# Final batch of the feed-forward: moving the last weight chunk's hi/lo split earlier on ScalarE and VectorE, and reordering the closing down-projection matmuls

A Trainium2 kernel in raw Bass, reviewed for correctness before it was run.

## The reference

~~~python
import numpy as np
import jax
import jax.numpy as jnp
def _softmax(x, axis=-1):
    return jax.nn.softmax(x, axis=axis)
def _gelu(x):
    return jax.nn.gelu(x, approximate=True)
def _silu(x):
    return jax.nn.silu(x)
def _sigmoid(x):
    return jax.nn.sigmoid(x)
def _layernorm(x, axis=-1, eps=1e-05):
    m = jnp.mean(x, axis=axis, keepdims=True)
    v = jnp.var(x, axis=axis, keepdims=True)
    return (x - m) / jnp.sqrt(v + eps)
def _scatter_add(tgt, idx, src, axis=0):
    return tgt.at[idx].add(src)
def _segment_sum(src, seg, n):
    return jax.ops.segment_sum(src, seg, n)
kernel_name = 'mk_decoder_postln_d1_seqx_r2_14f615'
def setup_inputs(seed: int=0):
    np.random.seed(seed)
    _w = jnp.asarray
    def _rec_inputs():
        import jax
        import jax.numpy as jnp
        _rk = jax.random.key(seed)
        x = -0.000125 + 0.9999 * jax.random.normal(jax.random.fold_in(_rk, 1), (16, 512, 512), jnp.float32)
        _lenS = 512 - jax.random.randint(jax.random.fold_in(_rk, 7), (16,), 0, max(1, 512 // 4) + 1, jnp.int32)
        _lenS2 = 512 - jax.random.randint(jax.random.fold_in(_rk, 8), (16,), 0, max(1, 512 // 4) + 1, jnp.int32)
        _ctx_1024P = jax.random.normal(jax.random.fold_in(_rk, 11), (16, 16, 512), jnp.float32)
        _ctx_1024c = jax.random.dirichlet(jax.random.fold_in(_rk, 511), 0.3 * jnp.ones((16,), jnp.float32), (16, 512))
        _ctx_1024t = jnp.einsum('bsk,bkd->bsd', _ctx_1024c, _ctx_1024P)
        _ctx_1024t = _ctx_1024t * jax.lax.rsqrt(jnp.mean(jnp.square(_ctx_1024t)) + 1e-12) * 0.953939
        ctx_1024 = -1.52775e-05 + 0.999936 * (_ctx_1024t + 0.3 * jax.random.normal(jax.random.fold_in(_rk, 611), (16, 512, 512), jnp.float32))
        return (x, ctx_1024)
    x, ctx_1024 = _rec_inputs()
    def _L0_attn_setup():
        import jax, jax.numpy as jnp
        import numpy as np
        N_EMBD = 512
        N_HEAD = 16
        HEAD_SIZE = N_EMBD // N_HEAD
        B, T = (8, 2048)
        EPS = 0.001
        key = jax.random.key(seed)
        k1, k2, k3 = jax.random.split(key, 3)
        x = jax.random.normal(k1, (B, T, N_EMBD), dtype=jnp.float32)
        Wqkv = jax.random.normal(k2, (3 * N_EMBD, N_EMBD), dtype=jnp.float32) * 0.02
        bqkv = jnp.zeros((3 * N_EMBD,), dtype=jnp.float32)
        Wproj = jax.random.normal(k3, (N_EMBD, N_EMBD), dtype=jnp.float32) * 0.02
        bproj = jnp.zeros((N_EMBD,), dtype=jnp.float32)
        scale = jnp.asarray(1.0 / np.sqrt(HEAD_SIZE), dtype=jnp.float32)
        return {'x': x, 'Wqkv': Wqkv, 'bqkv': bqkv, 'Wproj': Wproj, 'bproj': bproj, 'scale': scale}
    _L0_attn_all = _L0_attn_setup()
    _L0_attn_in = {k: v for k, v in _L0_attn_all.items() if k in ('Wqkv', 'bqkv', 'Wproj', 'bproj', 'scale')}
    del _L0_attn_all
    def _L0_xattn_setup():
        import jax, jax.numpy as jnp
        import numpy as np
        N_HEADS = 4
        IN_FEATURES = 512
        def _channel_attention(qm, km, vm, scale):
            b, n, c = qm.shape
            d = c // N_HEADS
            qh = qm.reshape(b, n, N_HEADS, d).transpose(0, 2, 3, 1)
            kh = km.reshape(b, n, N_HEADS, d).transpose(0, 2, 3, 1)
            vh = vm.reshape(b, n, N_HEADS, d).transpose(0, 2, 3, 1)
            scores = jnp.einsum('bhdn,bhen->bhde', qh, kh) * scale
            attn = jax.nn.softmax(scores, axis=-1)
            out = jnp.einsum('bhde,bhen->bhdn', attn, vh)
            return out.transpose(0, 3, 1, 2).reshape(b, n, c)
        key = jax.random.key(seed)
        ks = jax.random.split(key, 20)
        B, HW, C = (2, 8192, 512)
        inp = {'q': jax.random.normal(ks[0], (B, HW, C), dtype=jnp.float32), 'k': jax.random.normal(ks[1], (B, HW, C), dtype=jnp.float32), 'v': jax.random.normal(ks[2], (B, HW, C), dtype=jnp.float32)}
        names = ['wqg', 'bqg', 'wkg', 'bkg', 'wvg', 'bvg', 'wql', 'bql', 'wkl', 'bkl', 'wvl', 'bvl', 'wp', 'bp']
        for i, n in enumerate(names):
            inp[n] = jax.random.normal(ks[3 + i], (C,), dtype=jnp.float32)
        return inp
    _L0_xattn_all = _L0_xattn_setup()
    _L0_xattn_in = {k: v for k, v in _L0_xattn_all.items() if k in ('wqg', 'bqg', 'wkg', 'bkg', 'wvg', 'bvg', 'wql', 'bql', 'wkl', 'bkl', 'wvl', 'bvl', 'wp', 'bp')}
    del _L0_xattn_all
    def _L0_ffn_setup():
        import jax, jax.numpy as jnp
        import numpy as np
        D_MODEL = 512
        D_FF = 2048
        NUM_EXPERTS = 8
        B, N = (16, 512)
        key = jax.random.key(seed)
        ks = jax.random.split(key, 7)
        s_in = 1.0 / np.sqrt(D_MODEL)
        s_ff = 1.0 / np.sqrt(D_FF)
        return {'x': jax.random.normal(ks[0], (B, N, D_MODEL), dtype=jnp.float32), 'Wr': jax.random.uniform(ks[1], (D_MODEL, NUM_EXPERTS), jnp.float32, -s_in, s_in), 'br': jax.random.uniform(ks[2], (NUM_EXPERTS,), jnp.float32, -s_in, s_in), 'W1': jax.random.uniform(ks[3], (NUM_EXPERTS, D_MODEL, D_FF), jnp.float32, -s_in, s_in), 'b1': jax.random.uniform(ks[4], (NUM_EXPERTS, D_FF), jnp.float32, -s_in, s_in), 'W2': jax.random.uniform(ks[5], (NUM_EXPERTS, D_FF, D_MODEL), jnp.float32, -s_ff, s_ff), 'b2': jax.random.uniform(ks[6], (NUM_EXPERTS, D_MODEL), jnp.float32, -s_ff, s_ff)}
    _L0_ffn_all = _L0_ffn_setup()
    _L0_ffn_in = {k: v for k, v in _L0_ffn_all.items() if k in ('Wr', 'br', 'W1', 'b1', 'W2', 'b2')}
    del _L0_ffn_all
    return {'x': x, 'ctx_1024': ctx_1024, 'L0_attn_Wqkv': _L0_attn_in['Wqkv'], 'L0_attn_bqkv': _L0_attn_in['bqkv'], 'L0_attn_Wproj': _L0_attn_in['Wproj'], 'L0_attn_bproj': _L0_attn_in['bproj'], 'L0_attn_scale': _L0_attn_in['scale'], 'L0_xattn_wqg': _L0_xattn_in['wqg'], 'L0_xattn_bqg': _L0_xattn_in['bqg'], 'L0_xattn_wkg': _L0_xattn_in['wkg'], 'L0_xattn_bkg': _L0_xattn_in['bkg'], 'L0_xattn_wvg': _L0_xattn_in['wvg'], 'L0_xattn_bvg': _L0_xattn_in['bvg'], 'L0_xattn_wql': _L0_xattn_in['wql'], 'L0_xattn_bql': _L0_xattn_in['bql'], 'L0_xattn_wkl': _L0_xattn_in['wkl'], 'L0_xattn_bkl': _L0_xattn_in['bkl'], 'L0_xattn_wvl': _L0_xattn_in['wvl'], 'L0_xattn_bvl': _L0_xattn_in['bvl'], 'L0_xattn_wp': _L0_xattn_in['wp'], 'L0_xattn_bp': _L0_xattn_in['bp'], 'L0_ffn_Wr': _L0_ffn_in['Wr'], 'L0_ffn_br': _L0_ffn_in['br'], 'L0_ffn_W1': _L0_ffn_in['W1'], 'L0_ffn_b1': _L0_ffn_in['b1'], 'L0_ffn_W2': _L0_ffn_in['W2'], 'L0_ffn_b2': _L0_ffn_in['b2']}
def reference(x, ctx_1024, L0_attn_Wqkv, L0_attn_bqkv, L0_attn_Wproj, L0_attn_bproj, L0_attn_scale, L0_xattn_wqg, L0_xattn_bqg, L0_xattn_wkg, L0_xattn_bkg, L0_xattn_wvg, L0_xattn_bvg, L0_xattn_wql, L0_xattn_bql, L0_xattn_wkl, L0_xattn_bkl, L0_xattn_wvl, L0_xattn_bvl, L0_xattn_wp, L0_xattn_bp, L0_ffn_Wr, L0_ffn_br, L0_ffn_W1, L0_ffn_b1, L0_ffn_W2, L0_ffn_b2):
    import jax
    import jax.numpy as jnp
    def _L0_attn_ref(x, Wqkv, bqkv, Wproj, bproj, scale):
        import jax, jax.numpy as jnp
        import numpy as np
        N_EMBD = 512
        N_HEAD = 16
        HEAD_SIZE = N_EMBD // N_HEAD
        B, T = (8, 2048)
        EPS = 0.001
        Bsz, Tlen, C = x.shape
        H, D = (N_HEAD, HEAD_SIZE)
        qkv = jnp.einsum('btc,ec->bte', x, Wqkv) + bqkv
        q, k, v = jnp.split(qkv, 3, axis=-1)
        q = q.reshape(Bsz, Tlen, H, D) * scale
        k = k.reshape(Bsz, Tlen, H, D) * scale
        v = v.reshape(Bsz, Tlen, H, D)
        q = jax.nn.elu(q) + 1.0
        k = jax.nn.elu(k) + 1.0
        kv = k * v
        k_cumsum = jnp.cumsum(k, axis=1)
        kv_cumsum = jnp.cumsum(kv, axis=1)
        denom = jnp.einsum('bthd,bthd->bth', q, k_cumsum)
        denom = jnp.clip(denom, EPS, None)[..., None]
        y = q * kv_cumsum / denom
        y = y.reshape(Bsz, Tlen, C)
        return jnp.einsum('btc,ec->bte', y, Wproj) + bproj
    def _L0_xattn_ref(q, k, v, wqg, bqg, wkg, bkg, wvg, bvg, wql, bql, wkl, bkl, wvl, bvl, wp, bp):
        import jax, jax.numpy as jnp
        import numpy as np
        N_HEADS = 4
        IN_FEATURES = 512
        def _channel_attention(qm, km, vm, scale):
            b, n, c = qm.shape
            d = c // N_HEADS
            qh = qm.reshape(b, n, N_HEADS, d).transpose(0, 2, 3, 1)
            kh = km.reshape(b, n, N_HEADS, d).transpose(0, 2, 3, 1)
            vh = vm.reshape(b, n, N_HEADS, d).transpose(0, 2, 3, 1)
            scores = jnp.einsum('bhdn,bhen->bhde', qh, kh) * scale
            attn = jax.nn.softmax(scores, axis=-1)
            out = jnp.einsum('bhde,bhen->bhdn', attn, vh)
            return out.transpose(0, 3, 1, 2).reshape(b, n, c)
        scale = IN_FEATURES ** (-0.5)
        att_global = _channel_attention(q * wqg + bqg, k * wkg + bkg, v * wvg + bvg, scale)
        att_local = _channel_attention(q * wql + bql, k * wkl + bkl, v * wvl + bvl, scale)
        att = att_global + att_local
        return 2.0 * att * wp + bp
    def _L0_ffn_ref(x, Wr, br, W1, b1, W2, b2):
        import jax, jax.numpy as jnp
        import numpy as np
        D_MODEL = 512
        D_FF = 2048
        NUM_EXPERTS = 8
        B, N = (16, 512)
        scores = jnp.einsum('bh,he->be', x.mean(axis=1), Wr) + br
        top1 = jnp.argmax(scores, axis=-1)
        w1 = W1[top1]
        c1 = b1[top1]
        w2 = W2[top1]
        c2 = b2[top1]
        h = jax.nn.relu(jnp.einsum('bnh,bhf->bnf', x, w1) + c1[:, None, :])
        out = jnp.einsum('bnf,bfh->bnh', h, w2) + c2[:, None, :]
        return out
    x = _layernorm(x + _L0_attn_ref(x, L0_attn_Wqkv, L0_attn_bqkv, L0_attn_Wproj, L0_attn_bproj, L0_attn_scale), axis=-1)
    x = _layernorm(x + _L0_xattn_ref(x, ctx_1024, ctx_1024, L0_xattn_wqg, L0_xattn_bqg, L0_xattn_wkg, L0_xattn_bkg, L0_xattn_wvg, L0_xattn_bvg, L0_xattn_wql, L0_xattn_bql, L0_xattn_wkl, L0_xattn_bkl, L0_xattn_wvl, L0_xattn_bvl, L0_xattn_wp, L0_xattn_bp), axis=-1)
    x = _layernorm(x + _L0_ffn_ref(x, L0_ffn_Wr, L0_ffn_br, L0_ffn_W1, L0_ffn_b1, L0_ffn_W2, L0_ffn_b2), axis=-1)
    return x
_drawn_inputs = setup_inputs
def setup_inputs(seed=0):
    import zlib
    import numpy as np
    out = dict(_drawn_inputs(seed))
    spreads = {'L0_attn_bqkv': (0.0, 0.8), 'L0_attn_bproj': (0.0, 0.1)}
    factors = {'L0_attn_Wqkv': 8.0, 'L0_attn_Wproj': 8.0, 'L0_ffn_b1': 5.453, 'L0_ffn_b2': 4.437}
    for name, (base, spread) in spreads.items():
        noise = np.random.default_rng([zlib.crc32(name.encode()), seed]).standard_normal(out[name].shape)
        drawn = base * np.exp(spread * noise) if base else spread * noise
        out[name] = jnp.asarray(drawn.astype(out[name].dtype))
    for name, factor in factors.items():
        out[name] = (out[name] * factor).astype(out[name].dtype)
    return out
~~~

## The kernel before

This version passed the check below.

Parts that the change does not touch are left out, as marked.

~~~python
import numpy as np
import concourse.bass as bass
from concourse import mybir
from contextlib import ExitStack
F32 = mybir.dt.float32
F32R = mybir.dt.float32r
U32 = mybir.dt.uint32
ALU = mybir.AluOpType
ACT = mybir.ActivationFunctionType
AX = mybir.AxisListType
P = 128
NB = 16
T = 512
C = 512
CC = C // P
TT = T // P
HD = 32
NH = C // HD
XH = 4
DFF = 2048
FC = DFF // P
NE = 8
SEG = P // TT
SUM = 32
EPS_DEN = 0.001
EPS_LN = 1e-05
XSCALE = float(C) ** -0.5
HALVES = 2 * FC
JOBS = 3 * CC
NQ = 3
NR = 2
NW = 4
NX = 3
LAST = FC - 4
# ... lines 35 to 41 left out
def at(i, h, slot):
    return next((b for b in range(max(i - 3, 0), min(i + 2, NB)) if slot[b] == HALVES * (i - b) + h), None)
def step(i, h):
    for b in range(max(i - 3, 0), min(i + 2, NB)):
        n = HALVES * (i - b) + h - int(FFN[b])
# ... lines 47 to 49 left out
JOB = [plan(*p) for p in ((0, 0, -12, -1), (1, 2, -9, 0), (2, 3, -3, 1), (4, 5, -1, 3), (5, 6, 1, 4), (6, 7, 2, 5), (10, 11, 4, 9), (11, 12, 6, 10), (12, 13, 7, 11), (14, 15, 8, 11), (15, 16, 10, 14), (16, 17, 12, 15))]
SPLIT_1 = plan(-1, 14)
LOAD_X = plan(17)
LOAD_CTXT = plan(18)
LOAD_XT = plan(20)
LOAD_CTX = plan(25, 23, 23)
DEN = plan(19, 17)
RALL = plan(20, 18)
SPREAD = plan(21, 20)
HIGH = plan(22, 20, 21)
LOW = plan(23, 21)
PROJECT = plan(25, 23)
CTX_SUM = plan(26, 24)
SPLIT_X = plan(29, 27)
NORM_1 = plan(31, 29)
GRAM = plan(33)
SCORES = plan(34)
CTX_ROW = plan(35)
X_SUM = plan(36)
EXPS = plan(39)
WEIGH = plan(40, 40, 41)
TURN = plan(43, 44, 44)
CONST = plan(44, 46, 45)
ATTEND = plan(45, 46, 46)
NORM_2 = plan(51, 52, 52)
MEAN = plan(54, 56, 55)
ROUTE = plan(56, 57, 57)
CHOOSE = plan(57, 58, 56)
FFN = plan(64, 62)
def build(nc, d, out):
    wq_dram = nc.dram_tensor("wq_scratch", [JOBS, P, 2 * CC * P], F32, kind="Internal").ap()
    with ExitStack() as ctx:
        def sb(name, shape, dt=F32):
            return ctx.enter_context(nc.sbuf_tensor(name, shape, dt))
        def sem(name):
            return ctx.enter_context(nc.semaphore(name))
# ... lines 86 to 100 left out
        X = [sb(f"x{n}", [P, TT, C]) for n in range(NX)]
# ... lines 102 to 107 left out
        WKG, BKG, WKL, BKL, WVG, BVG, WVL, BVL = range(8)
# ... lines 109 to 118 left out
        WQG, BQG, WQL, BQL, WP, BP = range(6)
# ... lines 120 to 137 left out
        M0, M1, M2, H_PS = (ctx.enter_context(nc.psum_tensor(n, [P, 512], F32)) for n in ("m0", "m1", "m2", "h_ps"))
        acc = [ctx.enter_context(nc.psum_tensor(f"acc{t}", [P, C], F32)) for t in range(TT)]
        AB = [M0, M1]
# ... lines 141 to 144 left out
        TR_BANK = [M2, M0, M1, M2]
# ... lines 146 to 187 left out
        JOB_MM = (k_mm, v_mm, q_mm)
# ... lines 189 to 203 left out
        def up_bank(b, f):
            return (H_PS, M0, M1, M2)[f - LAST] if b == NB - 1 and f >= LAST else H_PS
        def h_part(usual, last, b, f):
            return last[:, f - LAST, :] if b == NB - 1 and f >= LAST else usual[:, f % 2, :]
        block = ctx.enter_context(nc.Block())
        MADE = 12 + 5 * TT
# ... lines 210 to 212 left out
        def _(sp):
# ... lines 214 to 242 left out
            for i in range(NB + 3):
                for h in range(HALVES):
# ... lines 245 to 292 left out
                    if (g := step(i, h + 5)) is not None:
                        if g >= NR:
                            sp.wait_ge(wlo_done, g - NR + 1)
                        sp.dma_start(raw[:, g % NR, :],
                                     d["w12"][bass.ds(expert, 1), g % FC].rearrange("a p n -> p (a n)")).then_inc(we_in[g % NR], 16)
            sp.wait_ge(stored, 16 * (NB - 1 + TT))
        @block.gpsimd
        def _(pool):
# ... lines 301 to 309 left out
            for s in range(TT):
                rows_s = slice(s * SEG, s * SEG + SEG)
                part = head_mask[rows_s]
                masks += [(part, ALU.is_ge, 0.0, -C + HD - 1, [[-P, CC], [-1, P]], HD),
# ... lines 314 to 316 left out
                          (low_rows[rows_s, :], ALU.is_ge, -1.0, NH - 1, [[0, 1]], -1)]
            for n, (m, op, fill, base, pattern, step_p) in enumerate(masks):
                pool.wait_ge(made, 9 + n)
                pool.affine_select(out=m, in_=m, compare_op=op, fill=fill, base=base, pattern=pattern,
# ... lines 321 to 359 left out
            def mix(i, h):
# ... lines 361 to 376 left out
                if (z := at(i, h, FFN + 43)) is not None:
                    if z < NB - 1:
                        rstd_of(2, z)
                    else:
                        for t in range(TT):
                            rstd_of_tile(t)
# ... lines 383 to 409 left out
        def _(act):
# ... lines 411 to 413 left out
            def feature(a, cc, n):
                mm, done, col = ((k_mm, ek_done, CC + cc), (q_mm, eq_done, cc))[n]
                act.wait_ge(mm, CC * a + cc + 1)
                if n == 0:
                    if (due := upto(a, CC, cc)) is not None:
                        act.wait_ge(q_done, due)
                else:
                    act.wait_ge(k_done, CC * a + cc + 1)
                ps = bank(a, 3 * cc + 2 * n)
                act.activation(e_f[:, :], ps[:, :], ACT.Exp, bias=sb_qkv[:, col:col + 1], scale=scale[:, 0:1]).then_inc(done, 1)
                act.activation(r_f[:, :], ps[:, :], ACT.Relu, bias=sb_qkv[:, col:col + 1], scale=scale[:, 0:1]).then_inc(done, 1)
            def split_x(a):
# ... lines 426 to 428 left out
                for n in range(2):
                    act.activation(xT_hi[:, 2 * n:2 * n + 2, :], xT_raw[:, 2 * n:2 * n + 2, :], ACT.Copy).then_inc(xhi_done, 1)
            def normalise(n, b):
                x = X[b % NX]
                for t in range(TT):
                    if n == 2 and b == NB - 1:
                        act.wait_ge(shift_done[n], b + t + 1)
                    elif t == 0:
# ... lines 437 to 449 left out
            def split_x2(b, j):
                act.wait_ge(tr_mm, CC * b + j + 1)
                if (due := upto(b - 1, FC, FC)) is not None:
                    act.wait_ge(up_mm, due)
                act.activation(x2T_hi[:, j, :], TR_BANK[j][:, :], ACT.Copy).then_inc(x2hi_done, 1)
            def split_w(g):
                act.wait_ge(we_in[g % NR], 16 * (g // NR) + 16)
                if g >= NW:
                    act.wait_ge(down_mm, g - NW + 1)
                elif g == 0:
                    act.wait_ge(q_mm, 2 * CC)
                    for n in range(NQ):
                        act.wait_ge(wq_st[n], 16 * CC)
                act.activation(we_hi[:, g % NW, :], raw[:, g % NR, :], ACT.Copy).then_inc(whi_done, 1)
            def hidden(b, f):
                n = FC * b + f
                act.wait_ge(up_mm, n + 1)
                if f == 0:
                    act.wait_ge(b1_in[b % 2], 16 * (b // 2) + 16)
                if n >= 2:
                    act.wait_ge(hlo_done, n - 1)
                act.activation(hid[:, f % 2, :], up_bank(b, f)[:, :], ACT.Relu, bias=b1[:, b % 2, f:f + 1]).then_inc(h_done, 1)
                act.wait_ge(h_done, n + 1)
                if b == NB - 1 and f >= LAST:
                    act.wait_ge(proj_mm, NB * TT)
                elif n >= 2:
                    act.wait_ge(down_mm, n - 1)
                act.activation(h_part(h_hi, xT_hi, b, f), hid[:, f % 2, :], ACT.Copy).then_inc(hhi_done, 1)
            def mix(i, h):
                if (b := at(i, h, FFN)) is not None:
                    split_x2(b, 3)
                for j, slot in enumerate(JOB):
                    if (a := at(i, h, slot)) is not None:
                        if a == 0 and 1 <= j <= JOBS - NQ:
                            split_job(j + NQ - 1)
                        if j % 3 != 1:
# ... lines 486 to 528 left out
                        act.activation(rden_all[rows_s, s * P:s * P + P], rden[rows_s, :], ACT.Copy).then_inc(rall_done, 1)
                for n in range(2):
                    if (a := at(i, h, HIGH + n)) is not None:
                        high_part(a, 2 * n)
                        high_part(a, 2 * n + 1)
                if (a := at(i, h, CTX_SUM)) is not None:
                    act.wait_ge(ctxT_in, 16 * a + 16)
                    if (due := upto(a - 1, 1, 1)) is not None:
                        act.wait_ge(diag_done, due)
                    if (due := upto(a - 1, TT, TT)) is not None:
                        act.wait_ge(x1c_done, due)
                    for hd in range(XH):
                        if (due := upto(a, XH, hd)) is not None:
                            act.wait_ge(csum_done, due)
                        act.activation(const_b[:, :], ctx_T[:, hd, :], ACT.Copy,
                                       accum_out=c_col[:, hd:hd + 1]).then_inc(csum_done, 1)
                if at(i, h, SPLIT_1) == 0:
                    act.wait_ge(xT1_in, 32)
                    act.activation(x2T_hi[:, 0:2, :], hid[:, :, :], ACT.Copy).then_inc(xhi_done, 1)
                    act.activation(x2T_hi[:, 2:4, :], x1_rest, ACT.Copy).then_inc(xhi_done, 1)
                if (a := at(i, h, SPLIT_X)) is not None and a > 0 and inside(a + 1):
                    split_x(a + 1)
                if (c := at(i, h, FFN - 1)) is not None:
                    for j in range(3):
                        split_x2(c, j)
                if (a := at(i, h, NORM_1)) is not None:
                    normalise(0, a)
            act.wait_ge(xT_in, 16)
            act.activation(xT_hi[:, 0:2, :], xT_raw[:, 0:2, :], ACT.Copy).then_inc(xhi_done, 1)
            split_job(0)
            act.wait_ge(xT_in2, 16)
            act.activation(xT_hi[:, 2:4, :], xT_raw[:, 2:4, :], ACT.Copy).then_inc(xhi_done, 1)
            split_job(1)
            split_job(2)
            act.wait_ge(preset, 4)
            for i in range(NB + 3):
                for h in range(HALVES):
                    mix(i, h)
                    if (g := step(i, h)) is not None:
                        hidden(g // FC, g % FC)
                    if (g := step(i, h + 3)) is not None:
                        split_w(g)
        @block.vector
        def _(dve):
            def split_job(j):
                dve.wait_ge(wqhi_done, j + 1)
                dve.tensor_tensor(held(j)[:, C:], staged(j), held(j)[:, 0:C].bitcast(F32), ALU.subtract).then_inc(wqlo_done, 1)
            def split_x(a):
                for n in range(2):
                    ns = slice(2 * n, 2 * n + 2)
                    dve.wait_ge(xhi_done, 2 * a + n + 1)
                    if (due := upto(a - 1, TT, TT)) is not None:
                        dve.wait_ge(proj_mm, due)
                    dve.tensor_tensor(xT_lo[:, ns, :], xT_raw[:, ns, :], xT_hi[:, ns, :].bitcast(F32), ALU.subtract).then_inc(xlo_done, 1)
            def keys(a, cc):
                dve.wait_ge(ek_done, 2 * CC * a + 2 * cc + 2)
                if (due := upto(a, CC, cc)) is not None:
                    dve.wait_ge(qk_done, due)
                dve.scalar_tensor_tensor(k_sum[:, :], e_f[:, :], 1.0, r_f[:, :], ALU.min, ALU.add).then_inc(k_done, 1)
            def values(a, cc):
                dve.wait_ge(v_mm, CC * a + cc + 1)
                dve.wait_ge(k_done, CC * a + cc + 1)
                if (due := upto(a, CC, cc)) is not None:
                    dve.wait_ge(num_done, due)
                dve.scalar_tensor_tensor(kv_sum[:, :], bank(a, 3 * cc + 1)[:, :], b_qkv[:, 2 * CC + cc:2 * CC + cc + 1],
                                         k_sum[:, :], ALU.add, ALU.mult).then_inc(kv_done, 1)
                dve.wait_ge(kv_done, CC * a + cc + 1)
                dve.tensor_tensor_scan(k_sum[:, :], k_sum[:, :], k_sum[:, :], 0.0, ALU.add, ALU.bypass).then_inc(kc_done, 1)
                dve.tensor_tensor_scan(kv_sum[:, :], kv_sum[:, :], kv_sum[:, :], 0.0, ALU.add, ALU.bypass).then_inc(kvc_done, 1)
            def queries(a, cc):
                dve.wait_ge(eq_done, 2 * CC * a + 2 * cc + 2)
                if (due := upto(a, CC, cc)) is not None:
                    dve.wait_ge(num_done, due)
                dve.scalar_tensor_tensor(q[:, :], e_f[:, :], 1.0, r_f[:, :], ALU.min, ALU.add).then_inc(q_done, 1)
                dve.wait_ge(q_done, CC * a + cc + 1)
                dve.wait_ge(kc_done, CC * a + cc + 1)
                dve.wait_ge(xlo_done, 2 * a + 2)
                if a == 1:
                    dve.wait_ge(den_mm, 1)
                dve.tensor_tensor(qk[:, cc, :], q[:, :], k_sum[:, :], ALU.mult).then_inc(qk_done, 1)
# ... lines 609 to 658 left out
            def residual3(z, t):
                if t < TT - 1:
                    dve.wait_ge(acc_mm, (TT - 1) * z + t + 1)
                else:
                    dve.wait_ge(down_mm, FC * z + (FC if z < NB - 1 else LAST + 1))
                dve.wait_ge(b2_done[z % 2], 16 * (z // 2) + 16)
                x = X[z % NX][:, t, :]
                dve.tensor_tensor(x, acc[t][:, :], x, ALU.add).then_inc(res3_done, 1)
            def row(n):
                return rows[:, n, :].rearrange("p (h e) -> p h e", h=XH)
            def per_channel(col):
                return col.unsqueeze(2).broadcast_to([P, XH, P])
            def scores_inner(c):
                dve.wait_ge(g_mm, c + 1)
                if (due := upto(c - 1, 4 * XH, 4 * XH)) is not None:
                    dve.wait_ge(av_done, due)
                for v, wqv in enumerate((WQG, WQL)):
                    dve.tensor_tensor(s_a[:, v, :, :], by_head, per_channel(cols[:, wqv, :]), ALU.mult).then_inc(sc_done, 1)
            def scores_ctx(c):
                dve.wait_ge(cb_done, c + 1)
                for v, bq in enumerate((BQG, BQL)):
                    dve.tensor_tensor(a_v[:, v, :, :], c_sb[:, :, :], per_channel(cols[:, bq, :]), ALU.mult).then_inc(sc_done, 1)
                dve.wait_ge(sc_done, 12 * c + 4)
                for v in range(2):
                    dve.tensor_tensor(s_a[:, v, :, :], s_a[:, v, :, :], a_v[:, v, :, :], ALU.add).then_inc(sc_done, 1)
                for v, wk in enumerate((WKG, WKL)):
                    dve.wait_ge(sc_done, 12 * c + 5 + v)
                    dve.tensor_tensor(s_a[:, v, :, :], s_a[:, v, :, :], row(wk), ALU.mult).then_inc(sc_done, 1)
# ... lines 687 to 692 left out
            def scores_bias(c):
                dve.wait_ge(sq_done, 3 * c + 3)
                dve.wait_ge(sc_done, 12 * c + 6)
                for v, bk in enumerate((BKG, BKL)):
                    dve.tensor_tensor(a_v[:, v, :, :], row(bk), per_channel(s_q[:, v, :]), ALU.mult).then_inc(sc_done, 1)
            def scores_max(c):
# ... lines 699 to 707 left out
            def weigh(c, v):
# ... lines 709 to 722 left out
                for h in range(XH):
                    dve.scalar_tensor_tensor(a_v[:, v, h, :], s_a[:, v, h, :], e_rec2[:, v, h:h + 1],
                                             rows[:, wv, h * P:h * P + P], ALU.mult, ALU.mult).then_inc(av_done, 1)
                    if v == 1 and h == 0:
                        dve.wait_ge(av_done, 4 * XH * c + 3 * XH)
                        dve.tensor_tensor(k_all[:, :], k_const[:, 0, :], k_const[:, 1, :], ALU.add).then_inc(kall_done, 1)
                    if v == 1 and h == 1:
                        dve.wait_ge(kall_done, c + 1)
                        if (due := upto(c - 1, 1, 1)) is not None:
# ... lines 732 to 752 left out
            def split_x2(b, j):
                dve.wait_ge(x2hi_done, CC * b + j + 1)
                if (due := upto(b - 1, FC, FC)) is not None:
                    dve.wait_ge(up_mm, due)
                dve.tensor_tensor(x2T_lo[:, j, :], TR_BANK[j][:, :], x2T_hi[:, j, :].bitcast(F32), ALU.subtract).then_inc(x2lo_done, 1)
            def split_w(g):
                dve.wait_ge(whi_done, g + 1)
                if g >= NW:
                    dve.wait_ge(down_mm, g - NW + 1)
                dve.tensor_tensor(we_lo[:, g % NW, :], raw[:, g % NR, :], we_hi[:, g % NW, :].bitcast(F32), ALU.subtract).then_inc(wlo_done, 1)
            def hidden(b, f):
                n = FC * b + f
                dve.wait_ge(hhi_done, n + 1)
                if b == NB - 1 and f >= LAST:
                    dve.wait_ge(proj_mm, NB * TT)
                elif n >= 2:
                    dve.wait_ge(down_mm, n - 1)
                dve.tensor_tensor(h_part(h_lo, xT_lo, b, f), hid[:, f % 2, :], h_part(h_hi, xT_hi, b, f).bitcast(F32), ALU.subtract).then_inc(hlo_done, 1)
            def mix(i, h):
                if (b := at(i, h, FFN)) is not None:
                    split_x2(b, 3)
                if at(i, h, SCORES) == 0:
                    dve.wait_ge(consts_in, 16 * 3)
                    dve.wait_ge(masks_done, 3)
                    dve.reduce_sum(expert_sum[:, :], ident[:, :].rearrange("p (s r) -> p r s", s=CC)[:, 0:NE, :],
                                   AX.X).then_inc(experts_done, 1)
                for j, slot in enumerate(JOB):
                    if (a := at(i, h, slot)) is not None:
                        if a == 0 and 1 <= j <= JOBS - NQ:
                            split_job(j + NQ - 1)
                for j, slot in enumerate(JOB):
                    if (a := at(i, h, slot + 1)) is not None:
                        cc, part = divmod(j, 3)
# ... lines 786 to 799 left out
                if (c := at(i, h, X_SUM + 2)) is not None:
                    scores_max(c)
                if (z := at(i, h, FFN + 40)) is not None and z < NB - 1:
                    statistics(2, z, 0)
                    statistics(2, z, 1)
                for v in range(2):
                    if (c := at(i, h, WEIGH + v)) is not None:
                        weigh(c, v)
                if (z := at(i, h, FFN + 42)) is not None and z < NB - 1:
                    statistics(2, z, 2)
                    statistics(2, z, 3)
# ... lines 811 to 825 left out
                        times_reciprocal(a, 2 * n + 1)
                if (c := at(i, h, MEAN)) is not None:
                    logit_parts(c)
                if (a := at(i, h, LOW)) is not None:
                    for cc in range(CC):
                        low_part(a, cc)
                if (c := at(i, h, CHOOSE)) is not None:
                    choose(c)
                for t in range(TT):
                    if (a := at(i, h, PROJECT + 1 + t)) is not None:
                        residual1(a, t)
                        statistics(0, a, t)
                        if t == TT - 1:
                            moments(0, a)
                if at(i, h, SPLIT_1 + 1) == 0:
                    dve.wait_ge(xhi_done, 4)
                    dve.tensor_tensor(x2T_lo[:, 0:2, :], hid[:, :, :], x2T_hi[:, 0:2, :].bitcast(F32), ALU.subtract).then_inc(xlo_done, 1)
                    dve.tensor_tensor(x2T_lo[:, 2:4, :], x1_rest, x2T_hi[:, 2:4, :].bitcast(F32), ALU.subtract).then_inc(xlo_done, 1)
                if (a := at(i, h, SPLIT_X + 1)) is not None and a > 0 and inside(a + 1):
                    split_x(a + 1)
                if (c := at(i, h, FFN - 1)) is not None:
                    for j in range(3):
                        split_x2(c, j)
            dve.wait_ge(xhi_done, 1)
            dve.tensor_tensor(xT_lo[:, 0:2, :], xT_raw[:, 0:2, :], xT_hi[:, 0:2, :].bitcast(F32), ALU.subtract).then_inc(xlo_done, 1)
            split_job(0)
            dve.wait_ge(xhi_done, 2)
            dve.tensor_tensor(xT_lo[:, 2:4, :], xT_raw[:, 2:4, :], xT_hi[:, 2:4, :].bitcast(F32), ALU.subtract).then_inc(xlo_done, 1)
            split_job(1)
            split_job(2)
            dve.wait_ge(small_in, 16 * 3)
            dve.tensor_scalar(sb_qkv[:, :], b_qkv[:, :], scale[:, 0:1], None, ALU.mult).then_inc(preset, 1)
            dve.tensor_scalar(nbq[:, 0, :], cols[:, BQG, :], float(T), None, ALU.mult).then_inc(preset, 1)
            dve.tensor_scalar(nbq[:, 1, :], cols[:, BQL, :], float(T), None, ALU.mult).then_inc(preset, 1)
            dve.tensor_scalar(wp2[:, :], cols[:, WP, :], 2.0, None, ALU.mult).then_inc(preset, 1)
            dve.wait_ge(preset, 4)
            for i in range(NB + 3):
                for h in range(HALVES):
                    mix(i, h)
                    if (g := step(i, h + 2)) is not None:
                        split_w(g)
                    if (g := step(i, h - 1)) is not None:
                        hidden(g // FC, g % FC)
                    if (z := at(i, h, FFN + 33)) is not None:
                        for t in range(TT):
                            residual3(z, t)
                            if z == NB - 1:
                                statistics(2, z, t)
                                moments(2, z, [t])
        @block.tensor
        def _(pe):
            def qkv(a, cc, part):
                j = 3 * cc + part
                if a == 0:
                    pe.wait_ge(wqhi_done, j + 1)
                    pe.wait_ge(wqlo_done, j + 1)
                if a > 1:
                    pe.wait_ge(wq_in[j % NQ], 16 * (CC * (a - 2) + cc + 1))
                if part == 0 and cc > 0:
                    pe.wait_ge(kv_done, CC * a + cc)
                if part == 1 and cc > 0:
                    pe.wait_ge(eq_done, 2 * CC * a + 2 * cc)
                if part == 2:
                    pe.wait_ge(ek_done, 2 * CC * a + 2 * cc + 2)
                if j < 2 and a > 1:
                    pe.wait_ge(res1_done, TT * a - j)
                    pe.wait_ge(x2lo_done, CC * (a - 2) + 2 + j)
                w = held(j if a < 2 else j % NQ).rearrange("p (s t n) -> p s t n", s=2, t=CC)
                x_hi, x_lo = (x2T_hi, x2T_lo) if a == 1 else (xT_hi, xT_lo)
                for t in range(CC):
                    if j == 0 and t % 2 == 0:
                        pe.wait_ge(xhi_done, 2 * a + t // 2 + 1)
                        pe.wait_ge(xlo_done, 2 * a + t // 2 + 1)
                    pe.matmul(bank(a, j)[:, :], w[:, 0, t, :], x_hi[:, t, :], start=(t == 0), stop=False)
                    pe.matmul(bank(a, j)[:, :], w[:, 0, t, :], x_lo[:, t, :], start=False, stop=False)
                    last = pe.matmul(bank(a, j)[:, :], w[:, 1, t, :], x_hi[:, t, :], start=False, stop=(t == CC - 1))
                last.then_inc(JOB_MM[part], 1)
            def denominator(a):
                pe.wait_ge(qk_done, CC * a + CC)
                pe.wait_ge(kv_done, CC * a + CC)
                if a == 1:
                    pe.wait_ge(res1_done, TT)
                for cc in range(CC):
                    for s in range(TT):
                        last = pe.matmul(M0[s * SEG:s * SEG + SEG, 0:P], head_sum[:, cc, :], qk[:, cc, s * P:s * P + P],
                                         start=(cc == 0), stop=(cc == CC - 1))
                last.then_inc(den_mm, 1)
            def spread_reciprocal(a, cc):
                if cc == 0:
# ... lines 915 to 921 left out
            def project(a, t):
                if t == 0 and a == 0:
                    pe.wait_ge(wplo_done, 1)
                if t < 2:
                    pe.wait_ge(y_done, CC * a + 3 + t)
                else:
                    pe.wait_ge(res1_done, TT * a + t - 1)
                ts = slice(t * P, t * P + P)
                ps = AB[(t + 1) % 2][:, :]
                for j in range(CC):
                    if t == 0:
                        pe.wait_ge(ylo_done, CC * a + j + 1)
                    pe.matmul(ps, y_hi[:, j, ts], wp_hi[:, j, :], start=(j == 0), stop=False)
                    pe.matmul(ps, y_hi[:, j, ts], wp_lo[:, j, :], start=False, stop=False)
                    last = pe.matmul(ps, y_lo[:, j, ts], wp_hi[:, j, :], start=False, stop=(j == CC - 1))
                last.then_inc(proj_mm, 1)
            def gram(c):
                pe.wait_ge(x1_done, TT * c + TT)
# ... lines 940 to 944 left out
                for h in range(XH):
                    hs = slice(h * P, h * P + P)
                    for t in range(TT):
                        last = pe.matmul(by_head[:, h, :], X[c % NX][:, t, hs], ctx_tok[:, t, hs], start=(t == 0), stop=(t == TT - 1))
                last.then_inc(g_mm, 1)
            def ctx_sums(c):
                pe.wait_ge(diag_done, c + 1)
                pe.wait_ge(sc_done, 12 * c + 2)
                pe.matmul(by_head, ones_r[:, :], diag[:, 0, :, :], start=True, stop=False)
                pe.matmul(by_head, ones_r[:, :], diag[:, 1, :, :], start=False, stop=True).then_inc(c_mm, 1)
            def x_sums(c):
                pe.wait_ge(xsum_done, (TT - 1) * c + TT - 1)
                pe.wait_ge(cb_done, c + 1)
                for h in range(XH):
                    last = pe.matmul(col_ps[:, h, :], x_sum[:, h * P:h * P + P], ones[:, 0:SUM], start=True, stop=True)
                last.then_inc(sx_mm, 1)
            def means(e):
                pe.wait_ge(x2sum_done, (TT - 1) * e + TT - 1)
                pe.wait_ge(res2_done, TT * e + TT)
                for j in range(CC):
                    last = pe.matmul(mean_ps[j * SEG:j * SEG + SEG, :], ones[:, 0:SEG], x_sum[:, j * P:j * P + P],
                                     start=True, stop=True)
                last.then_inc(mean_mm, 1)
            def route(e):
                if e == 0:
# ... lines 970 to 972 left out
            def attention_T(c):
                pe.wait_ge(asum_done, c + 1)
                pe.wait_ge(sx_done, c + 1)
                for h in range(XH):
                    last = pe.transpose(M2[:, h * P:h * P + P], a_v[:, 0, h, :], ident[:, :])
                last.then_inc(aT_mm, 1)
            def constants(c):
                pe.wait_ge(diag2_done, c + 1)
                pe.wait_ge(aT_done, c + 1)
                pe.matmul(by_head, ones_r[:, :], diag[:, 0, :, :], start=True, stop=False)
                pe.matmul(by_head, ones_r[:, :], diag[:, 1, :, :], start=False, stop=True).then_inc(kb_mm, 1)
            def attend(c, t):
                if t == 0:
# ... lines 986 to 993 left out
                for h in range(XH):
                    last = pe.matmul(ps[:, h * P:h * P + P], ctx_T[:, h, t * P:t * P + P], aT[:, h, :], start=True, stop=True)
                last.then_inc(out_mm, 1)
            def transpose_x2(b, j):
                if j == 0:
# ... lines 999 to 1003 left out
                if j == 3:
                    pe.wait_ge(x2lo_done, CC * b + 1)
                for t in range(TT):
                    last = pe.transpose(TR_BANK[j][:, t * P:t * P + P], X[b % NX][:, t, j * P:j * P + P], ident[:, :])
                last.then_inc(tr_mm, 1)
            def up(b, f):
                g = FC * b + f
                pe.wait_ge(whi_done, g + 1)
                pe.wait_ge(wlo_done, g + 1)
                if b == NB - 1 and f > LAST:
                    pe.wait_ge(x2lo_done, CC * NB)
                elif g > 0:
                    pe.wait_ge(h_done, g)
                ps = up_bank(b, f)[:, :]
                for j in range(CC):
                    js = slice(j * P, j * P + P)
                    if f == 0:
                        pe.wait_ge(x2lo_done, CC * b + j + 1)
                    pe.matmul(ps, we_hi[:, g % NW, js], x2T_hi[:, j, :], start=(j == 0), stop=False)
                    pe.matmul(ps, we_hi[:, g % NW, js], x2T_lo[:, j, :], start=False, stop=False)
                    last = pe.matmul(ps, we_lo[:, g % NW, js], x2T_hi[:, j, :], start=False, stop=(j == CC - 1))
                last.then_inc(up_mm, 1)
            def down(b, f):
                g = FC * b + f
                pe.wait_ge(hhi_done, g + 1)
                pe.wait_ge(hlo_done, g + 1)
                for t in range(TT):
                    ts = slice(t * P, t * P + P)
                    if f == 0:
                        if (due := upto(b - 1, TT, t + 1)) is not None:
                            pe.wait_ge(res3_done, due)
                    for n, (hx, wx) in enumerate(((h_hi, we_hi), (h_hi, we_lo), (h_lo, we_hi))):
                        last = pe.matmul(acc[t][:, :], hx[:, f % 2, ts], wx[:, g % NW, C:], start=(f == 0 and n == 0),
                                         stop=(f == FC - 1 and n == 2))
                    if f == FC - 1 and t < TT - 1:
                        last.then_inc(acc_mm, 1)
                last.then_inc(down_mm, 1)
            def down_last():
                b = NB - 1
                for t in range(TT):
                    ts = slice(t * P, t * P + P)
                    for f in range(LAST, FC):
                        g = FC * b + f
                        if t == 0:
                            pe.wait_ge(hhi_done, g + 1)
                            pe.wait_ge(hlo_done, g + 1)
                        for n, (hx, wx) in enumerate(((xT_hi, we_hi), (xT_hi, we_lo), (xT_lo, we_hi))):
                            last = pe.matmul(acc[t][:, :], hx[:, f - LAST, ts], wx[:, g % NW, C:], start=False,
                                             stop=(f == FC - 1 and n == 2))
                    last.then_inc(acc_mm if t < TT - 1 else down_mm, 1)
            def mix(i, h):
                if (b := at(i, h, FFN)) is not None:
                    transpose_x2(b, 3)
                for j, slot in enumerate(JOB):
                    if (a := at(i, h, slot)) is not None:
                        qkv(a, j // 3, j % 3)
                if (c := at(i, h, GRAM)) is not None:
                    gram(c)
                if (c := at(i, h, CTX_ROW)) is not None:
                    ctx_sums(c)
                if (c := at(i, h, X_SUM)) is not None:
                    x_sums(c)
                if (c := at(i, h, TURN)) is not None:
                    attention_T(c)
                if (c := at(i, h, CONST)) is not None:
                    constants(c)
                for t in range(TT):
                    if (c := at(i, h, ATTEND + t)) is not None:
                        attend(c, t)
                if (a := at(i, h, DEN)) is not None:
                    if a == 0:
                        pe.wait_ge(made, MADE)
                        pe.wait_ge(consts_in, 16 * 3)
                        pe.wait_ge(masks_done, 3)
                    denominator(a)
                for n in range(2):
                    if (a := at(i, h, SPREAD + n)) is not None:
                        spread_reciprocal(a, 2 * n)
                        spread_reciprocal(a, 2 * n + 1)
                if (c := at(i, h, MEAN)) is not None:
                    means(c)
                if (c := at(i, h, ROUTE)) is not None:
                    route(c)
                if (c := at(i, h, FFN - 1)) is not None:
                    for j in range(3):
                        transpose_x2(c, j)
                for t in range(TT):
                    if (a := at(i, h, PROJECT + t)) is not None:
                        project(a, t)
            for i in range(NB + 3):
                for h in range(HALVES):
                    mix(i, h)
                    if (g := step(i, h)) is not None:
                        up(g // FC, g % FC)
                    if (g := step(i, h - 3)) is not None:
                        if g < NB * FC - FC + LAST:
                            down(g // FC, g % FC)
                        elif g == NB * FC - 1:
                            down_last()
def kernel(**inputs):
# ... lines 1104 to 1117 left out
    wq, wk, wv = np.split(g["L0_attn_Wqkv"], 3, axis=0)
    w1 = g["L0_ffn_W1"].reshape(NE, CC, P, FC, P).transpose(0, 3, 2, 1, 4).reshape(NE, FC, P, C)
    w2 = g["L0_ffn_W2"].reshape(NE, FC, P, C)
    laid = {
        "xT": channels(g["x"]),
# ... lines 1123 to 1135 left out
        "w12": np.concatenate([w1, w2], axis=3),
        "b1": g["L0_ffn_b1"].reshape(NE, FC, P).transpose(0, 2, 1),
        "b2": g["L0_ffn_b2"],
    }
    nc = bacc.Bacc("TRN2", target_bir_lowering=False, num_devices=1, dynamic_dma_scratch_size=2048)
    arrays, d = {}, {}
    for name, a in laid.items():
        a = np.ascontiguousarray(a)
        arrays[f"in_{name}"] = a
        d[name] = nc.dram_tensor(f"in_{name}", a.shape, mybir.dt.from_np(a.dtype), kind="ExternalInput").ap()
    out = nc.dram_tensor("out_dram", (NB, P, TT, C), F32, kind="ExternalOutput").ap()
# ... lines 1147 to 1151 left out
~~~

## The change

The change shortens the tail of the last batch. The hi/lo split of the final weight chunk (g = 255) moves ahead of `hidden` for chunk 252 on both ScalarE and VectorE, so it no longer sits between the last hidden activations. `down_last` now runs the chunks that are ready for output tiles 0 and 1 first, then their final chunk, then tiles 2 and 3. TensorE therefore has work while the last hidden chunk is still being split.

~~~diff
--- before.py
+++ after.py
@@ -564,10 +564,12 @@
             for i in range(NB + 3):
                 for h in range(HALVES):
                     mix(i, h)
                     if (g := step(i, h)) is not None:
+                        if g == NB * FC - FC + LAST:
+                            split_w(NB * FC - 1)
                         hidden(g // FC, g % FC)
-                    if (g := step(i, h + 3)) is not None:
+                    if (g := step(i, h + 3)) is not None and g < NB * FC - 1:
                         split_w(g)
         @block.vector
         def _(dve):
             def split_job(j):
@@ -861,11 +863,13 @@
             dve.wait_ge(preset, 4)
             for i in range(NB + 3):
                 for h in range(HALVES):
                     mix(i, h)
-                    if (g := step(i, h + 2)) is not None:
+                    if (g := step(i, h + 2)) is not None and g < NB * FC - 1:
                         split_w(g)
                     if (g := step(i, h - 1)) is not None:
+                        if g == NB * FC - FC + LAST:
+                            split_w(NB * FC - 1)
                         hidden(g // FC, g % FC)
                     if (z := at(i, h, FFN + 33)) is not None:
                         for t in range(TT):
                             residual3(z, t)
@@ -1039,19 +1043,20 @@
                         last.then_inc(acc_mm, 1)
                 last.then_inc(down_mm, 1)
             def down_last():
                 b = NB - 1
-                for t in range(TT):
+                early = [(t, f) for t in range(2) for f in range(LAST, FC - 1)] + [(t, FC - 1) for t in range(2)]
+                for t, f in early + [(t, f) for t in range(2, TT) for f in range(LAST, FC)]:
                     ts = slice(t * P, t * P + P)
-                    for f in range(LAST, FC):
-                        g = FC * b + f
-                        if t == 0:
-                            pe.wait_ge(hhi_done, g + 1)
-                            pe.wait_ge(hlo_done, g + 1)
-                        for n, (hx, wx) in enumerate(((xT_hi, we_hi), (xT_hi, we_lo), (xT_lo, we_hi))):
-                            last = pe.matmul(acc[t][:, :], hx[:, f - LAST, ts], wx[:, g % NW, C:], start=False,
-                                             stop=(f == FC - 1 and n == 2))
-                    last.then_inc(acc_mm if t < TT - 1 else down_mm, 1)
+                    g = FC * b + f
+                    if t == 0:
+                        pe.wait_ge(hhi_done, g + 1)
+                        pe.wait_ge(hlo_done, g + 1)
+                    for n, (hx, wx) in enumerate(((xT_hi, we_hi), (xT_hi, we_lo), (xT_lo, we_hi))):
+                        last = pe.matmul(acc[t][:, :], hx[:, f - LAST, ts], wx[:, g % NW, C:], start=False,
+                                         stop=(f == FC - 1 and n == 2))
+                    if f == FC - 1:
+                        last.then_inc(acc_mm if t < TT - 1 else down_mm, 1)
             def mix(i, h):
                 if (b := at(i, h, FFN)) is not None:
                     transpose_x2(b, 3)
                 for j, slot in enumerate(JOB):
~~~

## The check

The check is the build for the chip, then a run in the instruction-level simulator with its race detector on. The run must end, and the outputs must be finite and agree with the reference within bounds. The ways it can end:

A. it passes
B. a data race: two accesses to the same memory (SBUF, PSUM or DRAM) that nothing orders, a PSUM bank conflict among them
C. a semaphore race: a wait that different increments can meet, or an increment or clear that is not ordered with a wait and can change what the wait sees
D. deadlock or hang: instructions wait on each other for ever, whether the build finds the cycle, the simulator stops, or the run times out
E. NaN or inf turns up in an output or on the way
F. wrong values: finite, but they differ from the reference by more than the check allows
G. a read of memory that was never written or still holds another tile's data, or an access out of bounds
H. the build refuses the kernel: no space, an operand or instruction that the hardware rules do not allow, or a check of the builder such as low-precision accumulation
I. the chip stops the program with an error

## The review, before the run

The order below assumes that `step` yields chunk f at relative half 2f. Its return lines are not shown, but `HALVES = 2 * FC` and the offsets used imply it. The relevant numbers are NB·FC = 256, first tail chunk 252, NW = 4 and NR = 2.

**New order on each engine (last batch)**
- ScalarE: split_w(253), split_w(255), hidden(252), split_w(254), hidden(253), hidden(254), hidden(255).
- VectorE: split_w(253), split_w(255), hidden(252), split_w(254), hidden(253), and so on.
- TensorE: up(252), down(251), up(253), up(254), up(255), down_last.

On both splitting engines chunk 255 now precedes chunk 254. Every consumer still reads `whi_done` and `wlo_done` as "chunks 0..g are done".

**Deadlock**
- ScalarE split_w(255) waits `we_in[1]` ≥ 2048. That DMA waits `wlo_done` ≥ 254, which VectorE split_w(253) supplies earlier.
- It also waits `down_mm` ≥ 252. down(251) needs only up(252) and hidden(251), both reachable.
- VectorE split_w(255) waits `whi_done` ≥ 256, so it needs ScalarE split_w(254), which follows hidden(252).
- That hidden needs `up_mm` ≥ 253 and `hlo_done` ≥ 251, and VectorE hidden(251) is already done. There is no cycle.

**Slot reuse**
- `we_hi`/`we_lo` slot 3: `down_mm` ≥ 252 means chunk 251 is finished. Safe.
- `raw` slot 1: DMA 255 waits for VectorE split_w(253). Slot 0: DMA 254 waits `wlo_done` ≥ 253. Both safe.

**VectorE reading `we_hi`**
- split_w(255) waits for 256, so ScalarE has finished both splits.
- split_w(254) waits 255 and comes later in VectorE order. Safe.

**TensorE reading `we_lo`: the least trusted place**
- up(254) waits `pe.wait_ge(whi_done, g + 1)` and `pe.wait_ge(wlo_done, g + 1)`, both 255.
- VectorE's 255th `wlo_done` increment now comes from split_w(255), which writes slot 3. The 256th comes from split_w(254), which writes `we_lo[:, 2, :]`.
- up(254) reads `we_lo[:, g % NW, js]`, which is slot 2, so 255 no longer covers its data.
- No other wait helps. For f = 14 the branch `if b == NB - 1 and f > LAST` waits only `x2lo_done`, and the `h_done` wait is skipped. up(253) waits only for 254.
- After the 255th increment VectorE still has hidden(252) to run before it starts split_w(254). TensorE may meanwhile reach the third matmul of j = 0 and read slot 2.
- The write of `we_lo` slot 2 and its read in up(254) are therefore unordered.
- The `whi_done` side is saved by accident: `wlo_done` = 255 implies `whi_done` = 256.
- up(255) waits 256 on both, which covers both chunks.

**Effect on values**
- Slot 2 would hold the low parts of chunk 250. These are finite and only correction terms, so the numerical damage may be small.
- The race detector should therefore report before any value comparison. Nothing is uninitialised.

**down_last**
- All t = 0 visits precede the t = 1 visits of the same f, so the `hhi_done`/`hlo_done` waits hold for t = 1, and in program order for t = 2 and 3.
- Interleaving tiles 0 and 1 uses separate `acc` tensors, each one full bank, with `start=False`. No accumulation bits are cleared.
- `acc_mm` rises in order t = 0, 1, 2 at f = 15. `down_mm` ends at 252 + 1 = 253, matching `FC * z + LAST + 1` in `residual3`.
- The down matmuls read `we_lo` slot 2 only after up(255) has waited for 256. Safe.

**Semaphore race**: each of `whi_done` and `wlo_done` is incremented by one in-order engine, so the counts are deterministic. They just mean the wrong chunk.

Chances: A 4%, B 86%, C 3%, D 2%, E 0.5%, F 3%, G 1%, H 0.3%, I 0.2%.

Forecast: B

## The result

The version failed with a data race.

~~~text
RaceCondition: Single-core race (core 0)
READ(we_lo) without proper synchronization with prior op WRITE(we_lo) which is DVE instruction #2579, but this READ is only synchronized with DVE instructions through #2577.
Prior Instruction I-14586 : DVE TensorTensor wait:S[down_mm]>=251 out=[dt.float32r@we_lo_set+2048:[[4096, 128], [1, 1024]]] in=[dt.float32@raw_set:[[2048, 128], [1, 1024]], dt.float32@we_hi_set+2048:[[4096, 128], [1, 1024]]] op=AluOpType.subtract  update:S[wlo_done]++1
Current Instruction I-27660 :  PE Matmult out=[dt.float32@m1_set:[[512, 128], [1, 512]]] in=[dt.float32r@x2T_hi_set:[[2048, 128], [1, 512]], dt.float32r@we_lo_set+2048:[[4096, 128], [1, 128]]] start_tensor_calc=False stop_tensor_calc=False tile_size=(128, 128) tile_position=(0, 0) 
~~~

## The repair

A later version passed the same check. Against the failing version:

~~~diff
--- before.py
+++ after.py
@@ -559,19 +559,19 @@
             act.wait_ge(xT_in2, 16)
             act.activation(xT_hi[:, 2:4, :], xT_raw[:, 2:4, :], ACT.Copy).then_inc(xhi_done, 1)
             split_job(1)
             split_job(2)
             act.wait_ge(preset, 4)
             for i in range(NB + 3):
                 for h in range(HALVES):
                     mix(i, h)
                     if (g := step(i, h)) is not None:
-                        if g == NB * FC - FC + LAST:
+                        if g == NB * FC - FC + LAST + 1:
                             split_w(NB * FC - 1)
                         hidden(g // FC, g % FC)
                     if (g := step(i, h + 3)) is not None and g < NB * FC - 1:
                         split_w(g)
         @block.vector
         def _(dve):
             def split_job(j):
                 dve.wait_ge(wqhi_done, j + 1)
                 dve.tensor_tensor(held(j)[:, C:], staged(j), held(j)[:, 0:C].bitcast(F32), ALU.subtract).then_inc(wqlo_done, 1)
@@ -861,19 +861,19 @@
             dve.tensor_scalar(nbq[:, 1, :], cols[:, BQL, :], float(T), None, ALU.mult).then_inc(preset, 1)
             dve.tensor_scalar(wp2[:, :], cols[:, WP, :], 2.0, None, ALU.mult).then_inc(preset, 1)
             dve.wait_ge(preset, 4)
             for i in range(NB + 3):
                 for h in range(HALVES):
                     mix(i, h)
                     if (g := step(i, h + 2)) is not None and g < NB * FC - 1:
                         split_w(g)
                     if (g := step(i, h - 1)) is not None:
-                        if g == NB * FC - FC + LAST:
+                        if g == NB * FC - FC + LAST + 1:
                             split_w(NB * FC - 1)
                         hidden(g // FC, g % FC)
                     if (z := at(i, h, FFN + 33)) is not None:
                         for t in range(TT):
                             residual3(z, t)
                             if z == NB - 1:
                                 statistics(2, z, t)
                                 moments(2, z, [t])
         @block.tensor
~~~

## Which parts matter

Each of these was run through the same check:

- only the part of the repair at lines 568 to 568 (from `if g == NB * FC - FC + LAST:`) of the failing version: failed with a data race, as before
- only the part of the repair at lines 870 to 870 (from `if g == NB * FC - FC + LAST:`) of the failing version: failed with a data race ("RaceCondition: Single-core race (core 0) / READ(we_hi) without proper synchronization with prior op WRITE(we_hi) which is Activation instruction #1702, but this READ is only synchronized with Activation instructions through #1701. / Prior Instruction I-7951 : ACT Activation wait:S[down_mm]>=251 out=[dt.float32r@we_hi_set+2048:[[4096, 128], [1, 1024]]] in=[dt.float32@raw_set:[[2048, 128], [1, 1024]], 0, 1, 0] func=ActivationFunctionType.Copy  update:S[whi_done]++1")

## Why

The fault is the order in which chunks 254 and 255 are split, against counters that record only how many splits have finished. `split_w(g)` ends with `.then_inc(wlo_done, 1)` on VectorE and `.then_inc(whi_done, 1)` on ScalarE. `up` waits `pe.wait_ge(whi_done, g + 1)` and `pe.wait_ge(wlo_done, g + 1)`. A count of g + 1 means "chunk g is written" for every g only while each engine splits in chunk order.

The change calls `split_w(NB * FC - 1)`, chunk 255, when `g == NB * FC - FC + LAST`, that is before `hidden` of chunk 252. Chunk 254 comes later through the ordinary call. VectorE therefore runs split 253, split 255, hidden 252, split 254. The count reaches 254 with chunk 253, 255 with chunk 255 and 256 with chunk 254.

`up` for chunk 254 waits for 255 on both counters, so it is released by the split of 255. It reads `we_lo[:, g % NW, js]`, slot 2, which VectorE need not yet have written for chunk 254. The `elif g > 0` wait on `h_done` is skipped there because f = 14 exceeds `LAST` = 12. `x2lo_done` says nothing about `we_lo`.

The message fits line by line:
- The writer waits `S[down_mm]>=251`. With `g - NW + 1` this gives g = 254, and its output starts at `+2048`, slot 2 of 1024-wide slots.
- The reader writes `m1_set`, which `up_bank` gives for f − LAST = 2, so it is also chunk 254. It pairs `x2T_hi` at offset 0 with `we_lo`, which is the third matmul of j = 0.
- The write is DVE #2579 and the read is ordered through #2577. That matches split 255, hidden 252, split 254 as three consecutive VectorE instructions.

In this version the ScalarE half is hidden. VectorE's split of 255 waits `whi_done` ≥ 256, so `wlo_done` = 255 already implies both ScalarE splits.

The repair changes the condition to `LAST + 1` on both engines. The early split then sits before hidden 253 and after the split of 254. Each engine again splits 253, 254, 255, so count 255 again stands for chunk 254. This is a cure: the waits regain their meaning.

Both lines are needed:
- With only line 568 changed, VectorE still splits 255 before 254, and the race remains as before.
- With only line 870 changed, ScalarE still splits out of order. The race moves to `we_hi`, and the unordered write again waits `S[down_mm]>=251`, so it is chunk 254. VectorE's split of 254 waits for `whi_done` ≥ 255, which ScalarE's split of 255 now meets; its other wait, on `down_mm`, does not cover ScalarE's split of 254.

The reader in that second run is not printed. VectorE's split of 254 is the first candidate, because `up` for 254 waits for the `wlo_done` increment that this split makes.

The rewritten `down_last` and the `g < NB * FC - 1` guards are untouched by the repair and pass with it, so they are not part of the fault. The return lines of `step` are left out, so the position of each call rests on the offsets and on the instruction numbers. Whether the early read would have pushed the outputs out of bounds is not shown (not run).

## On a chip

It can do harm on a chip: the architecture overview in the Trainium skill says that engines run in parallel and are ordered only by semaphores, so TensorE could use the low parts of chunk 250 still in `we_lo` slot 2, or a half-written slot, for chunk 254. By the code the result would be finite and wrong in a correction term; how often the timing would expose it and how large the error would be is not run.

## The review in hindsight

The review forecast B and was right, down to the instruction. The deciding step was to stop reading `wlo_done` as a chunk index and to ask which split makes the 255th increment: "VectorE's 255th `wlo_done` increment now comes from split_w(255)". It then checked whether any other wait in `up` for f = 14 covers slot 2, and found that the `h_done` wait is skipped there.

It named the third matmul of j = 0 and placed hidden(252) between the two splits. The tool's reader and the gap from #2577 to #2579 agree with both.

Its remark that the `whi_done` side is "saved by accident" is borne out by the run with only line 870 changed. Once VectorE splits in order again, the `we_hi` race appears. The review shows no real flaw that bears on the result.

## What to carry to other kernels

A wait of the form `wait_ge(done, g + 1)` covers chunk g for every g only while the producer finishes chunks in order. When a change moves one producer call ahead of another, recount which call makes each increment, and check every consumer whose threshold is a count that a different call now makes.

When two engines produce paired buffers, move the call on both and check each counter separately. Here one engine's order masked the other's fault, so repairing VectorE alone moved the race to the other buffer, and repairing ScalarE alone left the race as it was.
